# A change to a kernel

A Trainium2 kernel in raw Bass. Each change is traced through the code before it is run; then its result is given, and at the end why.

## The inputs

From the reference program:

~~~python
kernel_name = 'mk_xattn_ffn_d2_seqx_r8_e82ec3'
~~~

The reference program's inputs, by name, type and shape:

~~~text
x: float32 [32, 128, 128]
ctx_1024: float32 [32, 128, 128]
mask_BxS2_bf1: bool [32, 128]
L0_xattn_Wq: float32 [128, 128]
L0_xattn_bq: float32 [128]
L0_xattn_Wk: float32 [128, 128]
L0_xattn_bk: float32 [128]
L0_xattn_Wv: float32 [128, 128]
L0_xattn_bv: float32 [128]
L0_xattn_Wo: float32 [128, 128]
L0_xattn_bo: float32 [128]
L0_ffn_waff: float32 [8, 128]
L0_ffn_W1: float32 [8, 128, 512]
L0_ffn_b1: float32 [8, 512]
L0_ffn_W2: float32 [8, 512, 128]
L0_ffn_b2: float32 [8, 128]
L0_ffn_affinity_threshold: float32 []
L1_xattn_ln1_s: float32 [128]
L1_xattn_ln1_b: float32 [128]
L1_xattn_lnc_s: float32 [128]
L1_xattn_lnc_b: float32 [128]
L1_xattn_Wq: float32 [128, 1024]
L1_xattn_Wkv: float32 [128, 2048]
L1_xattn_null_kv: float32 [2, 64]
L1_xattn_Wo: float32 [1024, 128]
L1_xattn_lno_s: float32 [128]
L1_xattn_lno_b: float32 [128]
L1_ffn_w_gate: float32 [512, 128]
L1_ffn_w_up: float32 [512, 128]
L1_ffn_w_down: float32 [128, 512]
~~~

## The kernel

This version passes the check below. Parts that the changes do not touch are left out, as marked.

~~~python
from contextlib import ExitStack
import concourse.bass as bass
from concourse import mybir
ALU = mybir.AluOpType
ACT = mybir.ActivationFunctionType
BF16 = mybir.dt.bfloat16
F32 = mybir.dt.float32
I32 = mybir.dt.int32
U32 = mybir.dt.uint32
AX_X = mybir.AxisListType.X
P = 128
EPS_BLOCK = 1e-5
# ... lines 13 to 27 left out
def routing_state(nc, space, ctx):
    B, E, G = 32, 8, 8
    def sb(name, shape, dt=F32):
        return space.enter_context(nc.sbuf_tensor("r_" + name, shape, dt))
    def sem(name):
        return ctx.enter_context(nc.semaphore("r_" + name))
    t = dict(
        waffT=sb("waffT", [P, E]), wsq=sb("wsq", [P, E]), wsum=sb("wsum", [P, E]), wn=sb("wn", [P, E]),
        ones=sb("ones_f", [P, P]), ones_b=sb("ones_b", [P, P], BF16), before_t=sb("before_t", [P, P], BF16),
        weight=sb("weight", [P, E]), region=sb("region", [P, E]),
        vpe=sb("vpe", [P, 2]), rs2=sb("rs2", [P, B]), spread=sb("spread", [P, G]), xnorm=sb("xnorm", [P, G]),
        xnT=sb("xnT", [P, 2, P]), num=sb("num", [P, B, E]), den=sb("den", [P, 2, G, E]), aff=sb("aff", [P, B, E]),
# ... lines 40 to 49 stand in the diff
    H = 16
    HD = D // H
    Q4 = 4
    E = 8
    GROUPS = ((0, 8), (8, 16), (16, 24), (24, 28), (28, 32))
    NG = len(GROUPS)
    SPREAD = 2
    group_at = {z - 1: q for q, (a, z) in enumerate(GROUPS)}
    close_at = {z + (7 if q < SPREAD else 4): q for q, (a, z) in enumerate(GROUPS)}
    group_of = {r: q for q, (a, z) in enumerate(GROUPS) for r in range(a, z)}
    SCALE = float(HD) ** -0.5
    LOADS = ((0, 1), (1, 2), (2, 4), (4, 8), (8, 16), (16, 32))
    R = 32
# ... lines 63 to 68 stand in the diff
        return ctx.enter_context(nc.semaphore(name))
    negI, ident, mask4, minus_half, half = consts["negI"], consts["ident"], consts["mask4"], consts["minus_half"], consts["half"]
    cst = consts["ready"]
    wq, wk, wv, wo = (sb(f"l0_w{n}", [P, D]) for n in "qkvo")
    bq, bk = sb("l0_bq", [P, 1]), sb("l0_bk", [P, 1])
    bv, bo_row = sb("l0_bv", [P, 1]), sb("l0_bo", [P, D])
# ... lines 75 to 91 left out
    rt, rsem = route = routing_state(nc, space, ctx)
    w_in = sem("l0_w_in")
# ... lines 94 to 100 left out
    t_done, exp_ready, pv_done = sem("l0_t_done"), sem("l0_exp_ready"), sem("l0_pv_done")
    oev_ready, outp_done, on_ready = sem("l0_oev_ready"), sem("l0_outp_done"), sem("l0_on")
    oT_ready = sem("l0_oT_ready")
    x1_stats = sem("l0_x1_stats")
    xp, yp = psum[:, 0, :], psum[:, 6, :]
    maxp = [psum[:, i, :] for i in (1, 5)]
# ... lines 107 to 113 stand in the diff
        return 3 * b + part if b < 2 else b + 5
    def first_x(b):
        return tp[2][:, 0:S] if b == 1 else xp[:, 0:S]
    def sync_part(sp, after_first_loads):
        def load_x(i):
            a, z = LOADS[i]
            sp.dma_start(x_res[:, a:z, :], x[a:z].rearrange("b p d -> p b d")).then_inc(xc_ld[i] if i else x0_ld, 16)
# ... lines 121 to 138 left out
    def late_loads(sp):
        sp.dma_start(rt["waffT"][:], wr["waffT"]).then_inc(rsem["w_in"], 16)
        sp.dma_start(bo_row[:], w["bo"].partition_broadcast(P)).then_inc(rsem["w_in"], 16)
# ... lines 142 to 151 left out
    def pool_part(g, after_setup, before_loop):
        def x_rsqrt(b, s):
            g.wait_ge(cst, consts["n_ready"])
            g.wait_ge(mv_done, 2 * b + 2)
            nc.gpsimd.tensor_scalar_add(rs[:, s, 0:1], mv[:, s, 1:2], EPS_BLOCK).then_inc(rs_done, 1)
            g.wait_ge(rs_done, 2 * b + 1)
            nc.gpsimd.tensor_tensor(rs[:, s, 1:2], rs[:, s, 0:1], minus_half[:, 0:1], ALU.pow).then_inc(rs_done, 1)
# ... lines 159 to 164 left out
        def x_plus(b, s):
# ... lines 166 to 168 left out
            wait(g, x1_stats, 3 * (b - 2) + 1)
            nc.gpsimd.tensor_tensor(xb[:, s, :], x_res[:, b, :], bo_row[:], ALU.add).then_inc(xb_ready, 1)
        def setup_first():
            nc.gpsimd.memset(rt["zeros"][:], 0.0).then_inc(rsem["set"], 1)
        def setup_rest():
            nc.gpsimd.memset(rt["ones_b"][:], 1.0).then_inc(rsem["set"], 1)
            nc.gpsimd.memset(rt["before_t"][:], 1.0).then_inc(rsem["set"], 1)
            nc.gpsimd.memset(rt["seen"][:, 0, :], 0.0).then_inc(rsem["set"], 1)
            for e in range(E):
                nc.gpsimd.memset(rt["region"][:, e:e + 1], float(e * B * P))
                last = nc.gpsimd.memset(rt["weight"][:, e:e + 1], float(E - e))
# ... lines 180 to 183 left out
        def expert_norms():
            nc.gpsimd.tensor_tensor(rt["wn"][:], rt["wsum"][:], half[:, 0:E], ALU.pow).then_inc(rsem["wn"], 1)
        def route_norm(r):
            g.wait_ge(x1_stats, 3 * r + 3)
            s = slice(r % 2, r % 2 + 1)
            nc.gpsimd.tensor_scalar_add(rt["vpe"][:, s], stats2[:, r, 1:2], EPS_BLOCK).then_inc(rsem["rs2"], 1)
            g.wait_ge(rsem["rs2"], 2 * r + 1)
            nc.gpsimd.tensor_tensor(rt["rs2"][:, r:r + 1], rt["vpe"][:, s], minus_half[:, 0:1], ALU.pow).then_inc(rsem["rs2"], 1)
            if r >= SCALED:
                return
# ... lines 194 to 199 stand in the diff
            spread, xnorm, den = rt["spread"][:, 0:n], rt["xnorm"][:, 0:n], rt["den"][:, q % 2, 0:n, :]
            den_seq, first = rsem["den"], 5 * q
            g.wait_ge(rsem["rs2"], 2 * z)
            nc.gpsimd.tensor_scalar(spread, stats2[:, cols, 1], float(D), None, ALU.mult).then_inc(den_seq, 1)
            g.wait_ge(den_seq, first + 1)
            nc.gpsimd.tensor_tensor(xnorm, spread, half[:, 0:n], ALU.pow).then_inc(den_seq, 1)
            g.wait_ge(den_seq, first + 2)
            nc.gpsimd.tensor_tensor(spread, xnorm, rt["rs2"][:, cols], ALU.mult).then_inc(den_seq, 1)
            g.wait_ge(den_seq, first + 3)
            wait(g, rsem["choice"], 10 * (q - 2) + 7)
            nc.gpsimd.tensor_tensor(den, spread.unsqueeze(2).broadcast_to([P, n, E]),
                                    rt["wn"][:].unsqueeze(1).broadcast_to([P, n, E]), ALU.mult).then_inc(den_seq, 1)
            g.wait_ge(den_seq, first + 4)
            nc.gpsimd.tensor_scalar_add(den, den, 1e-9).then_inc(rsem["den"], 1)
        def scatter(r):
            if r == 0:
                g.wait_ge(rsem["z_out"], 16 * (TILES // ZCHUNK))
            g.wait_ge(rsem["place"], 4 * group_of[r] + 4)
            g.wait_ge(rsem["xn2"], r + 1)
            nc.gpsimd.indirect_dma_start(
                out=dram["xs"], out_offset=bass.IndirectOffsetOnAxis(ap=rt["pos_s"][:, r:r + 1].bitcast(U32), axis=0),
                in_=xn2[:, r, :], in_offset=None).then_inc(rsem["scat"], 16)
# ... lines 222 to 231 left out
        before_loop()
        g.wait_ge(rsem["w_in"], N_O)
        scattered = 0
        for b in range(B):
            if b == 1:
# ... lines 237 to 243 stand in the diff
            if b == 0:
                x_plus(0, 0)
            if b - 2 in group_at:
                denominators(group_at[b - 2])
            located = max([GROUPS[q][1] for c, q in close_at.items() if c < b], default=0)
            for _ in range(1 if b < 24 else 2 if b < 29 else 3):
# ... lines 250 to 260 stand in the diff
        def idle_products(n):
            for _ in range(n):
                nc.tensor.matmul(maxp[0][:, 0:S], ident[:], ident[:], start=True, stop=True)
        def x_transpose(b, s):
            pe.wait_ge(xn_ready, b + 1)
            if b == 2:
                pe.wait_ge(v_ready, 2)
            elif 2 < b < 6:
                pe.wait_ge(qz_ready, b)
            wait(pe, rsem["num"], b - 5)
            nc.tensor.transpose(first_x(b), xn[:, s, :], ident[:]).then_inc(xt_done, 1)
        def route_transpose(r):
            pe.wait_ge(rsem["xn2"], r + 1)
            if r >= LATE:
                pe.wait_ge(mx_ready, 4 * B)
                pe.wait_ge(rsem["xnT"], r)
            else:
                pe.wait_ge(qz_ready, min(r + 6, B))
            if r == B - 5:
                pe.wait_ge(rsem["num"], r)
            nc.tensor.transpose(xnp[r >= LATE], xn2[:, r, :], ident[:]).then_inc(rsem["xnt"], 1)
        def projections(b, s):
# ... lines 283 to 287 left out
            kp, qp, vp = (first_k[b], first_q[b], first_v[b]) if b < 2 else (xp, xp, xp)
# ... lines 289 to 295 left out
        def expert_sums():
            pe.wait_ge(rsem["wsq"], 2)
            pe.wait_ge(v_ready, 1)
            pe.wait_ge(rsem["w_in"], N_O)
            nc.tensor.matmul(yp[:, S:2 * S], bv[:].to_broadcast([P, P]), wo[:], start=True, stop=True)
            nc.tensor.matmul(yp[:, 0:E], rt["ones"][:], rt["wsq"][:], start=True, stop=True).then_inc(rsem["wsum_done"], 1)
        def affinity(r):
            pe.wait_ge(rsem["xnT"], r + 1)
            if r >= LATE:
                pe.wait_ge(mx_ready, 4 * B)
                pe.wait_ge(rsem["num"], r)
            elif r + 4 in close_at:
                pe.wait_ge(rsem["place"], 4 * close_at[r + 4] + 1)
            nc.tensor.matmul(nump[r >= LATE], rt["xnT"][:, r % 2, :], rt["waffT"][:], start=True, stop=True).then_inc(rsem["num_done"], 1)
        def places(q):
            a, z = GROUPS[q]
            n = z - a
            at_, rows = placep[:, 0:n * E], rt["tcrb"]
            pe.wait_ge(rsem["choice"], 10 * q + 7)
            pe.wait_ge(rsem["set"], 8)
            if q < SPREAD:
                pe.wait_ge(rsem["xnT"], z + 4)
            elif z + 5 <= B:
                pe.wait_ge(rsem["xnT"], z + 1)
# ... lines 320 to 328 stand in the diff
                nc.tensor.matmul(placep[:, E * (j + 1):E * n], rt["ones_b"][:], rows[:, a + j:a + j + 1, :].broadcast_to([P, n - 1 - j, E]),
# ... lines 330 to 335 stand in the diff
                pe.wait_ge(qz_ready, 1)
            elif u == 0 and b < 5:
                pe.wait_ge(qz_ready, b + 1)
            wait(pe, mx_ready, 4 * b + 2 * u)
            for j in range(Q4):
# ... lines 341 to 361 left out
        def values(b):
            wait(pe, x1_stats, 3 * (b - 1) + 1)
            if b == 0:
                pe.wait_ge(rsem["wsum"], 2)
            for k in range(4):
                pe.wait_ge(exp_ready, 4 * b + k + 1)
# ... lines 368 to 371 left out
        def back_transposes(b, s):
            pe.wait_ge(oev_ready, b + 1)
# ... lines 374 to 376 left out
        def o_transpose(b, s):
            pe.wait_ge(on_ready, 2 * b + 2)
            nc.tensor.transpose(yp[:, 0:S], on[:], ident[:]).then_inc(outp_done, 1)
        def output(b, s):
            if b == 0:
                pe.wait_ge(rsem["w_in"], N_O)
            pe.wait_ge(oT_ready, b + 1)
            nc.tensor.matmul(yp[:, S:2 * S], oT[:], wo[:], start=True, stop=True).then_inc(outp_done, 1)
        pe.wait_ge(cst, 2)
        idle_products(7)
        pe.wait_ge(cst, consts["n_ready"])
# ... lines 388 to 397 left out
        for b in range(B):
# ... lines 399 to 411 left out
            if b >= 4:
                affinity(b - 4)
# ... lines 414 to 430 left out
        affinity(B - 4)
        back_transposes(B - 1, 1)
        route_transpose(B - 3)
        places(NG - 2)
        affinity(B - 3)
        o_transpose(B - 1, 1)
        output(B - 1, 1)
        route_transpose(B - 2)
        expert_sums_part(0, 1)
# ... lines 440 to 450 stand in the diff
        def clear(c):
            act.dma_start(xs_rows[c].rearrange("p (r n) -> p r n", r=4),
                          rt["zeros"][:].unsqueeze(1).broadcast_to([P, 4, 704])).then_inc(rsem["z_out"], 16)
        def x_copy(b, s):
            act.wait_ge(xt_done, b + 1)
# ... lines 456 to 458 left out
        def route_copy(r):
            act.wait_ge(rsem["xnt"], r + 1)
            wait(act, rsem["num_done"], r - 1)
            nc.scalar.copy(rt["xnT"][:, r % 2, :], xnp[r >= LATE]).then_inc(rsem["xnT"], 1)
        def k_copy(b, s):
# ... lines 464 to 467 left out
            nc.scalar.activation(kT[:, b % 3, :], (first_k[b] if b < 2 else xp)[:, S:2 * S], ACT.Identity, bias=bk[:], scale=1.0).then_inc(kT_ready, 1)
        def v_copy(b, s):
# ... lines 470 to 473 left out
            nc.scalar.copy(v[:, b % 4, :, 0:HD], (first_v[b] if b < 2 else xp)[:, 3 * S:4 * S].rearrange("p (h d) -> p h d", h=H)).then_inc(v_ready, 1)
        def exps(b, s, k):
            act.wait_ge(t_done, 4 * b + k + 1)
            wait(act, pv_done, 4 * b + k - 3)
            nc.scalar.activation(pT[:, k, :], tp[k], ACT.Exp, scale=SCALE).then_inc(exp_ready, 1)
        def pv_copy(b, s):
            act.wait_ge(pv_done, 4 * b + 4)
            wait(act, outp_done, 3 * (b - 2) + 1)
            nc.scalar.copy(oev[:, s, :], yp).then_inc(oev_ready, 1)
        def o_copy(b, s):
            act.wait_ge(outp_done, 3 * b + 2)
            wait(act, outp_done, 3 * b)
            nc.scalar.copy(oT[:], yp[:, 0:S]).then_inc(oT_ready, 1)
        act.wait_ge(cst, consts["n_ready"])
        nc.scalar.activation(rt["ones"][:], ident[:], ACT.Identity, bias=1.0, scale=0.0).then_inc(rsem["wsq"], 1)
# ... lines 489 to 494 left out
        act.wait_ge(rsem["w_in"], N_O)
        nc.scalar.activation(rt["wsq"][:], rt["waffT"][:], ACT.Square).then_inc(rsem["wsq"], 1)
        for b in range(B):
            s, first, more = b % 2, b == 0, b + 2 < B
# ... lines 499 to 522 left out
    def vector_part(dve):
        def x_stats(b, s):
            x_loaded(dve, b)
            nc.vector.bn_stats(bn[:, s, :], x_res[:, b, :]).then_inc(mv_done, 1)
# ... lines 527 to 529 left out
        def x_norm(b, s):
            dve.wait_ge(rs_done, 2 * b + 2)
            nc.vector.tensor_scalar(xn[:, s, :], x_res[:, b, :], mv[:, s, 0:1], rs[:, s, 1:2],
                                    ALU.subtract, ALU.mult).then_inc(xn_ready, 1)
        def q_spread(b, s):
            if b == 0:
                dve.wait_ge(cst, consts["n_ready"])
# ... lines 537 to 539 left out
                dve.wait_ge(v_ready, b + 1)
            wait(dve, t_done, 4 * (b - 2))
            nc.vector.scalar_tensor_tensor(
                out=qz[:, b % 3, :, :], in0=(first_q[b] if b < 2 else xp)[:, 2 * S:3 * S].unsqueeze(1).broadcast_to([P, Q4, S]), scalar=bq[:],
                in1=mask4[:].unsqueeze(2).broadcast_to([P, Q4, S]), op0=ALU.add, op1=ALU.mult).then_inc(qz_ready, 1)
# ... lines 545 to 554 stand in the diff
            cols, n, seq, first = slice(a, z), z - a, rsem["choice"], 10 * q
            aff, tmp = rt["aff"][:, cols, :], rt["tmp"][:, 0:n, :]
            dve.wait_ge(seq, first + 1)
            dve.wait_ge(rsem["num"], z)
            nc.vector.tensor_tensor(aff, rt["num"][:, cols, :], tmp, ALU.mult).then_inc(seq, 1)
            dve.wait_ge(seq, first + 2)
            nc.vector.tensor_reduce(rt["mval"][:, cols], aff, AX_X, ALU.max).then_inc(seq, 1)
        def choose_score(q):
            a, z = GROUPS[q]
            cols, n, seq, first = slice(a, z), z - a, rsem["choice"], 10 * q
            aff, tmp, score, shape = rt["aff"][:, cols, :], rt["tmp"][:, 0:n, :], rt["score"][:, 0:n, :], [P, z - a, E]
            dve.wait_ge(seq, first + 3)
            nc.vector.tensor_tensor(tmp, aff, rt["mval"][:, cols].unsqueeze(2).broadcast_to(shape), ALU.is_equal).then_inc(seq, 1)
            dve.wait_ge(seq, first + 4)
            dve.wait_ge(rsem["set"], 7)
            nc.vector.tensor_tensor(score, tmp, rt["weight"][:].unsqueeze(1).broadcast_to(shape), ALU.mult).then_inc(seq, 1)
        def choose_expert(q):
            a, z = GROUPS[q]
            cols, n, seq, first = slice(a, z), z - a, rsem["choice"], 10 * q
            score, smax, shape = rt["score"][:, 0:n, :], rt["smax"][:, 0:n], [P, z - a, E]
            dve.wait_ge(seq, first + 5)
            nc.vector.tensor_reduce(smax, score, AX_X, ALU.max).then_inc(seq, 1)
            dve.wait_ge(seq, first + 6)
            nc.vector.tensor_tensor(rt["tcrb"][:, cols, :], score, smax.unsqueeze(2).broadcast_to(shape), ALU.is_equal).then_inc(seq, 1)
        def choose_seen(q):
            a, z = GROUPS[q]
            cols, n, seq, first = slice(a, z), z - a, rsem["choice"], 10 * q
            score, smax, tcr, shape = rt["score"][:, 0:n, :], rt["smax"][:, 0:n], rt["tcr"][:, cols, :], [P, z - a, E]
            nc.vector.tensor_tensor(tcr, score, smax.unsqueeze(2).broadcast_to(shape), ALU.is_equal).then_inc(seq, 1)
            dve.wait_ge(seq, first + 8)
            nc.vector.tensor_reduce(rt["gsum"][:], tcr.rearrange("p b e -> p e b"), AX_X, ALU.add).then_inc(seq, 1)
# ... lines 586 to 592 stand in the diff
            choose_seen(q)
        def choose_spread(q, part):
            if part == 0:
                choose_reciprocal(q)
            elif part == 1:
                choose_affinity(q)
            elif part == 2:
                choose_score(q)
            elif part == 3:
                choose_expert(q)
            elif part == 4:
                choose_seen(q)
        def locate_rows(q):
            a, z = GROUPS[q]
            cols, n, seq, first = slice(a, z), z - a, rsem["place"], 4 * q
            place = rt["place"][:, 0:n, :]
            dve.wait_ge(rsem["place_done"], q + 1)
            nc.vector.tensor_tensor(place, placep[:, 0:n * E].rearrange("p (b e) -> p b e", e=E),
                                    rt["region"][:].unsqueeze(1).broadcast_to([P, n, E]), ALU.add).then_inc(seq, 1)
            dve.wait_ge(seq, first + 1)
            nc.vector.tensor_tensor(place, place, rt["tcr"][:, cols, :], ALU.mult).then_inc(seq, 1)
        def locate_position(q):
            a, z = GROUPS[q]
            cols, n, seq, first = slice(a, z), z - a, rsem["place"], 4 * q
            dve.wait_ge(seq, first + 2)
            nc.vector.tensor_reduce(rt["posf"][:, cols], rt["place"][:, 0:n, :], AX_X, ALU.add).then_inc(seq, 1)
            dve.wait_ge(seq, first + 3)
# ... lines 620 to 629 left out
        def normalise(b, s):
            dve.wait_ge(outp_done, 3 * b + 1)
            o3 = yp.rearrange("p (h c) -> p h c", h=H)
# ... lines 633 to 635 left out
            nc.vector.tensor_tensor(on[:].rearrange("p (h d) -> p h d", h=H), o3[:, :, 0:HD],
                                    rden[:].unsqueeze(2).broadcast_to([P, H, HD]), ALU.mult).then_inc(on_ready, 1)
        def residual(b, s):
            dve.wait_ge(outp_done, 3 * b + 3)
            dve.wait_ge(xb_ready, b + 1)
            nc.vector.tensor_tensor(x_res[:, b, :], yp[:, S:2 * S], xb[:, s, :], ALU.add).then_inc(x1_stats, 1)
        def residual_stats(b, s):
            dve.wait_ge(x1_stats, 3 * b + 1)
# ... lines 644 to 653 stand in the diff
        x_stats(1, 1)
        x_norm(1, 1)
        q_spread(0, 0)
        q_spread(1, 1)
        maxima(0, 0, 0)
# ... lines 659 to 663 left out
        for b in range(B):
# ... lines 665 to 669 left out
            if b == 0:
                dve.wait_ge(rsem["wsum_done"], 1)
                nc.vector.tensor_copy(rt["wsum"][:], yp[:, 0:E]).then_inc(rsem["wsum"], 1)
                nc.vector.tensor_tensor(bo_row[:], yp[:, S:2 * S], bo_row[:], ALU.add).then_inc(rsem["wsum"], 1)
# ... lines 674 to 684 left out
            if b - 4 in group_at and SPREAD <= group_at[b - 4] < NG - 2:
                choose(group_at[b - 4])
            for q in range(SPREAD):
                choose_spread(q, b - GROUPS[q][1] - 2)
# ... lines 689 to 695 left out
            if b == B - 1:
                residual_stats(b - 1, 1 - s)
                route_scale(b - 2)
                choose(NG - 2)
            elif b >= 1:
# ... lines 701 to 704 left out
        normalise(B - 1, 1)
        route_scale(B - 2)
        locate(NG - 2)
        num_copy(B - 3)
        residual(B - 1, 1)
# ... lines 710 to 732 stand in the diff
            nc.gpsimd.affine_select(out=c[name][:], in_=c[name][:], compare_op=ALU.not_equal, fill=fill, base=0,
                                    pattern=[[-1, P]], channel_multiplier=1).then_inc(ready, 1)
        nc.gpsimd.affine_select(out=c["mask"][:], in_=c["mask"][:], compare_op=ALU.is_ge, fill=0.0, base=0,
                                pattern=[[-8, 16]], channel_multiplier=1).then_inc(ready, 1)
        g.wait_ge(ready, 5)
        nc.gpsimd.affine_select(out=c["mask"][:], in_=c["mask"][:], compare_op=ALU.is_ge, fill=0.0, base=7,
                                pattern=[[8, 16]], channel_multiplier=-1).then_inc(ready, 1)
        g.wait_ge(ready, 6)
        nc.gpsimd.tensor_tensor(c["mask4"][:], c["mask"][:, 0:4], c["mask"][:, 4:8], ALU.add).then_inc(ready, 1)
        for i in (2, 3):
            g.wait_ge(ready, 5 + i)
            nc.gpsimd.tensor_tensor(c["mask4"][:], c["mask4"][:], c["mask"][:, 4 * i:4 * i + 4], ALU.add).then_inc(ready, 1)
    c["n_ready"] = 9
    c["pool_part"] = pool_part
# ... lines 747 to 754 left out
def expert_block(nc, ctx, space, consts, w, psum, dram, route, l0, pos_g):
    B, D = 32, P
    E, F = 8, 512
    FC = F // P
    G = 4
    NG = B // G
    CAP_S, CAP_MIN = 256, 4
    NT = B + E - 1
    XT, YT, WT = 6, 4, 3
# ... lines 764 to 766 left out
    def sb(name, shape, dt=F32):
        return space.enter_context(nc.sbuf_tensor("e_" + name, shape, dt))
    def sem(name):
        return ctx.enter_context(nc.semaphore("e_" + name))
    rt, rsem = route
# ... lines 772 to 798 left out
    w_in, p_set = sem("w_in"), sem("p_set")
    dc_read, steps = sem("dc_read"), sem("steps")
    from_dve, from_pe, from_act = sem("from_dve"), sem("from_pe"), sem("from_act")
    LIST, CDS, SUM, LOGIT, PARTS, POS = 1, 2, 3, 4, 5, 6
# ... lines 803 to 817 left out
    def sync_weights(sp):
# ... lines 819 to 821 left out
        sp.dma_start(b2_row[:], w["b2"].partition_broadcast(P)).then_inc(w_in, 16)
        sp.dma_start(thr[:], w["thr"].partition_broadcast(P)).then_inc(w_in, 16)
        sp.dma_start(tile_no[:], w["tile_no"]).then_inc(w_in, 16)
    def sync_part(sp):
# ... lines 826 to 830 left out
        sp.wait_ge(rsem["scat"], 16 * B)
# ... lines 832 to 838 left out
    def pool_setup(g):
# ... lines 840 to 846 left out
    def pool_part(g, layer1_setup):
# ... lines 848 to 865 left out
    def sums_part(pe, first, end):
        if first == 0:
            pe.wait_ge(w_in, N_W)
            pe.wait_ge(from_act, GELU_B1)
            pe.wait_ge(*l0["exp_done"])
# ... lines 871 to 880 left out
    def tensor_part(pe, layer1_setup):
        layer1_setup.tensor(pe, l0["exp_done"], l0["done"], (dc_read, 2))
        pe.wait_ge(from_dve, LIST)
        pe.wait_ge(*l0["actp_free"])
        pe.wait_ge(*l0["pv_free"])
# ... lines 886 to 910 left out
        def affinity_sum():
            layer1_setup.wait_banks(pe, 2)
            pe.wait_ge(from_dve, SUM)
            pe.wait_ge(*l0["done"])
# ... lines 915 to 947 left out
    def scalar_part(act, layer1_setup):
# ... lines 949 to 955 left out
        def gelu(i):
# ... lines 957 to 959 left out
            for c in range(FC):
                last = nc.scalar.activation(hT[:, s, c * P:(c + 1) * P], psum[:, 1 + s, c * P:(c + 1) * P], ACT.Gelu,
                                            bias=w1t[:, slot, F + c:F + c + 1], scale=1.0)
# ... lines 963 to 965 left out
        for i in range(NT):
# ... lines 967 to 969 left out
            if i == 4:
                act.wait_ge(from_dve, LOGIT)
                nc.scalar.activation(red[:, 2:3], red[:, 1:2], ACT.Tanh, scale=0.5).then_inc(from_act, 1)
# ... lines 973 to 984 left out
    def vector_part(dve, layer1_setup):
        seq = Chain(dve, steps)
        dve.wait_ge(w_in, N_W)
        dve.wait_ge(p_set, 4)
        def floor(dst, src, whole, above):
            seq.then(nc.vector.tensor_copy(whole, src))
# ... lines 991 to 996 stand in the diff
        nc.vector.tensor_scalar(skip[:], nt[:], -1.0, float(B), ALU.mult, ALU.add)
        seq.then(nc.vector.tensor_reduce(last_tile[:], sums[:], AX_X, ALU.add))
        seq.then(nc.vector.tensor_tensor(cmp[:], last_tile[0:1, 0:E - 1].unsqueeze(1).broadcast_to([1, NT, E - 1]),
                                             tile_no[:, 0:NT].unsqueeze(2).broadcast_to([1, NT, E - 1]), ALU.is_le))
        nc.vector.tensor_reduce(eidf[:], cmp[:], AX_X, ALU.add)
        seq.then(nc.vector.tensor_tensor(jump[:], cmp[:], skip[0:1, 0:E - 1].unsqueeze(1).broadcast_to([1, NT, E - 1]), ALU.mult))
# ... lines 1003 to 1013 left out
        nc.vector.tensor_tensor(CD[:], Cc[:].unsqueeze(1).broadcast_to([P, E, D]), Dc[:], ALU.subtract).then_inc(from_dve, 1)
# ... lines 1015 to 1032 left out
            seq.then(nc.vector.tensor_tensor(rt["num"][:], rt["tcr"][:], shift[:].unsqueeze(1).broadcast_to([P, B, E]), ALU.mult))
            seq.then(nc.vector.tensor_reduce(posz[:], rt["num"][:], AX_X, ALU.add))
# ... lines 1035 to 1045 left out
        def spread_affinity(q):
            dve.wait_ge(rank_pe, 2 * q + 1)
            nc.vector.tensor_tensor(aT[:], partsT.unsqueeze(1).broadcast_to([K3, G, P]),
                                    consts["mask4"][0:K3, 0:G].unsqueeze(2).broadcast_to([K3, G, P]), ALU.mult).then_inc(aT_ready, 1)
        def own_distance(q):
            dve.wait_ge(rank_pe, 2 * q + 2)
            nc.vector.tensor_tensor(dd[:], rank.rearrange("p (b t) -> p b t", b=G),
                                    rt["mval"][:, G * q:G * q + G].unsqueeze(2).broadcast_to([P, G, P]), ALU.subtract).then_inc(cnt_seq, 1)
# ... lines 1054 to 1063 left out
        def gather_rows():
            dve.wait_ge(cnt_seq, 4 * NG)
# ... lines 1066 to 1117 left out
    return dict(sync_weights=sync_weights, sync=sync_part, pool_setup=pool_setup, gpsimd=pool_part, tensor=tensor_part,
                sums=sums_part, scalar_setup=scalar_setup, scalar=scalar_part, vector=vector_part,
                done=[(yt_done, NT), (zero_out, 16), (from_dve, POS)] + [(y_out[s], 16 * len(range(s, NT, YT))) for s in range(YT)])
def attention_ffn_block(nc, ctx, consts, w, wff, early, x_res, psum, before, gathered, out):
    B, S, D, F = 32, P, P, 512
    FC = F // P
    H, HD = 16, 64
# ... lines 1125 to 1127 left out
    G = P // H
    M = 1.5 * 2.0 ** 23
    FLOOR = 1e-5
    def sb(name, shape, dt=F32):
        return ctx.enter_context(nc.sbuf_tensor("a_" + name, shape, dt))
    def fb(name, shape, dt=F32):
        return ctx.enter_context(nc.sbuf_tensor("f_" + name, shape, dt))
    def sem(name):
        return ctx.enter_context(nc.semaphore("a_" + name))
    def fsem(name):
        return ctx.enter_context(nc.semaphore("f_" + name))
    negI, ident, identb, minus_half = consts["negI"], consts["ident"], consts["identb"], consts["minus_half"]
    Wq, Wk, Wo = early["Wq"], early["Wk"], early["Wo"]
    Wv = sb("Wv", [P, H * HD])
    nk_row, nv_row, nv_col = sb("nk_row", [P, HD]), sb("nv_row", [P, HD]), sb("nv_col", [P, 1])
    lift, lift_col, null_out = sb("lift", [P, 1]), sb("lift_col", [P, 1]), sb("null_out", [P, D])
    s1, b1, sc_, bc = sb("s1", [P, 1]), sb("b1", [P, 1]), sb("sc", [P, 1]), sb("bc", [P, 1])
    so_row, bo_row = sb("so_row", [P, D]), sb("bo_row", [P, D])
    mask8, mask_col = sb("mask8", [P, B], mybir.dt.uint8), sb("mask_col", [P, B])
    mrow8, mask_row = sb("mrow8", [P, B, S], mybir.dt.uint8), sb("mask_row", [P, B, S], BF16)
    cin = sb("cin", [P, 2, D])
    wf = fb("wf", [P, 3, F])
    bn = sb("bn", [P, 2, 2, 6])
    mv = sb("mv", [P, 2, 2, 2])
    rs, rt = sb("rs", [P, 2, 2]), sb("rt", [P, 2, 2])
# ... lines 1153 to 1179 left out
    w_in, p_set, setup_done = sem("w_in"), sem("p_set"), sem("setup_done")
# ... lines 1181 to 1192 left out
    t_done, exp_ready, pn_ready = sem("t_done"), sem("exp_ready"), sem("pn_ready")
# ... lines 1194 to 1198 left out
    f_in, wsum_done, wsum_all, w_seq = (fsem(n) for n in ("w_in", "wsum_done", "wsum_all", "w_seq"))
# ... lines 1200 to 1242 left out
    def sync_early(sp):
        sp.dma_start(Wq[:], w["Wq"].rearrange("d (n f) -> d n f", n=NP)).then_inc(w_in, 16)
        sp.dma_start(Wk[:], w["Wk"].rearrange("d (n f) -> d n f", n=NP)).then_inc(w_in, 16)
        sp.dma_start(Wo[:], w["Wo"].rearrange("(n p) d -> p n d", p=P)).then_inc(w_in, 16)
    def sync_weights(sp):
# ... lines 1248 to 1265 stand in the diff
            sp.dma_start(cin[:, b % 2, :], w["ctx"][b]).then_inc(cin_ld[b % 2], 16)
        def store(f):
            sp.wait_ge(x4_ready, f + 1)
            sp.dma_start(out[f], x4[:, f % 2, :]).then_inc(stored[f % 2], 16)
        def spread(b):
# ... lines 1271 to 1278 left out
            for half in range(2):
                for e in range(2):
                    rows = r_rows.rearrange("(e a i) q -> a e (i q)", a=2, e=2)[half, e]
                    sp.dma_start(r_all[e * HD:(e + 1) * HD, half, :], rows.partition_broadcast(HD)).then_inc(r_spread[half], 16)
        def turn_h(f):
            sp.wait_ge(hq_ready, f + 1)
            wait(sp, down_done, f)
            sp.dma_start_transpose(hqT[:].rearrange("p (c q) -> p c q", c=FC), hq[:]).then_inc(hq_in, 16)
# ... lines 1287 to 1301 left out
    def pool_setup(g):
        nc.gpsimd.memset(mx[:], 0.0).then_inc(p_set, 1)
    def pool_part(g):
# ... lines 1305 to 1310 left out
        def residual(b):
            slot_wait(g, y_in, b)
            nc.gpsimd.tensor_tensor(x_res[:, b, :], x_res[:, b, :], y[:, b, :], ALU.add).then_inc(x2_ready, 1)
# ... lines 1314 to 1318 left out
        def first_rsqrt(b):
# ... lines 1320 to 1322 left out
            nc.gpsimd.tensor_tensor(rs[:, b, 0:1], rt[:, b, 0:1], minus_half[:, 0:1], ALU.pow).then_inc(rs_ready, 1)
        def rsqrt(b):
# ... lines 1325 to 1330 left out
            nc.gpsimd.tensor_tensor(rs[:, s, :], rt[:, s, :], minus_half[:, 0:2], ALU.pow).then_inc(rs_ready, 1)
        def mask_columns(b):
            wait(g, sums_done, b - 1)
            nc.gpsimd.tensor_copy(mask_sel[:, b % 2, :, :].rearrange("p i m -> p (i m)")[:, ::(Q4 + 1) * G],
                                  mask_col[:, b:b + 1].broadcast_to([P, Q4])).then_inc(sel_ready, 1)
# ... lines 1336 to 1339 left out
        def out_rsqrt(b):
# ... lines 1341 to 1344 left out
            nc.gpsimd.tensor_tensor(rso[:, 1:2], rso[:, 0:1], minus_half[:, 0:1], ALU.pow).then_inc(rso_ready, 1)
        def x_plus(b):
            g.wait_ge(x2_ready, b + 1)
            wait(g, x3_stats, 5 * (b - 1) + 3)
            nc.gpsimd.tensor_tensor(xb[:], x_res[:, b, :], bo_row[:], ALU.add).then_inc(xb_ready, 1)
        def block_rsqrt(f):
            g.wait_ge(x3_stats, 5 * f + 5)
            nc.gpsimd.tensor_scalar_add(vpe[:], ag3[:, f % 2, 1:2], EPS_BLOCK).then_inc(rs3_ready, 1)
            g.wait_ge(rs3_ready, 2 * f + 1)
            nc.gpsimd.tensor_tensor(rs3[:, f % 2:f % 2 + 1], vpe[:], minus_half[:, 0:1], ALU.pow).then_inc(rs3_ready, 1)
# ... lines 1355 to 1425 left out
    class Setup:
# ... lines 1427 to 1447 left out
        def vector(self, dve):
# ... lines 1449 to 1460 left out
            for half in range(2):
                first, width = Q4 * G * half, Q4 * G
# ... lines 1463 to 1485 left out
        def context_rsqrt(self, g):
# ... lines 1487 to 1489 left out
            nc.gpsimd.tensor_tensor(rs[:, :, 1], rt[:, :, 1], minus_half[:, 0:2], ALU.pow).then_inc(pool_rs, 1)
# ... lines 1491 to 1501 left out
        def context_copy(self, act, b):
# ... lines 1503 to 1508 left out
            nc.scalar.activation(cT[:], setup_bank[:, b * S:(b + 1) * S], ACT.Identity, bias=1.0, scale=1.0).then_inc(cT_ready, 1)
# ... lines 1510 to 1512 left out
        def weight_magnitudes(self, dve):
            dve.wait_ge(f_in, 3 * 16)
# ... lines 1515 to 1817 left out
    def scalar_part(act):
# ... lines 1819 to 1847 left out
        def null_exp(b):
            act.wait_ge(row_ready, 2 * b + 2)
            wait(act, den_ready, b)
            nc.scalar.activation(pnT[:], mxT[:, 1, :], ACT.Exp, scale=SCALE).then_inc(pn_ready, 1)
# ... lines 1852 to 1863 left out
        def gate_tanh(f):
# ... lines 1865 to 1867 left out
            nc.scalar.activation(th[:], gate_of[f], ACT.Tanh, scale=sgh[:, f % 2:f % 2 + 1]).then_inc(th_ready, 1)
        def h_scale(f):
# ... lines 1870 to 1873 left out
            nc.scalar.activation(ht[:], h[:], ACT.Identity, scale=hr[:], bias=big_m[:]).then_inc(ht_ready, 1)
# ... lines 1875 to 1931 left out
    def vector_part(dve):
        def stats(b):
# ... lines 1934 to 1937 left out
            nc.vector.bn_stats(bn[:, s, 0, :], x_res[:, b, :]).then_inc(x2_stats, 1)
# ... lines 1939 to 1942 left out
        def first_stats(b):
            dve.wait_ge(x2_ready, b + 1)
            nc.vector.bn_stats(bn[:, b, 0, :], x_res[:, b, :]).then_inc(x2_stats, 1)
            dve.wait_ge(x2_stats, 5 + 2 * b)
            nc.vector.bn_aggr(mv[:, b, 0, :], bn[:, b, 0, :]).then_inc(x2_stats, 1)
        def first_norm(b):
            dve.wait_ge(x2_stats, 6 + 2 * b)
            dve.wait_ge(rs_ready, b + 1)
            nc.vector.tensor_scalar(xn[:, b, :], x_res[:, b, :], mv[:, b, 0, 0:1], rs[:, b, 0:1], ALU.subtract, ALU.mult).then_inc(xcn_ready, 1)
# ... lines 1952 to 1998 left out
        def out_norm(b):
# ... lines 2000 to 2002 left out
            nc.vector.tensor_tensor(on2[:], on[:], so_row[:], ALU.mult).then_inc(x3_stats, 1)
            dve.wait_ge(x3_stats, 5 * b + 2)
            dve.wait_ge(xb_ready, b + 1)
            nc.vector.tensor_tensor(x_res[:, b, :], on2[:], xb[:], ALU.add).then_inc(x3_stats, 1)
            dve.wait_ge(x3_stats, 5 * b + 3)
            nc.vector.bn_stats(bn3[:], x_res[:, b, :]).then_inc(x3_stats, 1)
# ... lines 2009 to 2011 left out
        def weight_signs(i):
            n = 4 + 2 * i
            dve.wait_ge(w_seq, n)
            nc.vector.tensor_scalar(wt[:], wf[:, i, :], wrec[:, i:i + 1], M, ALU.mult, ALU.add).then_inc(w_seq, 1)
            dve.wait_ge(w_seq, n + 1)
            nc.vector.tensor_scalar(wf[:, i, :], wt[:], -M, -1.0, ALU.add, ALU.max).then_inc(w_seq, 1)
# ... lines 2018 to 2021 left out
        def quantise_x(f):
            s, n = slice(f % 2, f % 2 + 1), 4 * f
            dve.wait_ge(rs3_ready, 2 * f + 2)
            nc.vector.tensor_scalar(fxn[:], x_res[:, f, :], ag3[:, f % 2, 0:1], rs3[:, s], ALU.subtract, ALU.mult).then_inc(fx_seq, 1)
# ... lines 2026 to 2061 left out
        def finish(f):
# ... lines 2063 to 2066 left out
            nc.vector.scalar_tensor_tensor(out=x4[:, f % 2, :], in0=down_of[f][:, 0:D], scalar=hd[:, f % 2:f % 2 + 1],
                                           in1=x_res[:, f, :], op0=ALU.mult, op1=ALU.add).then_inc(x4_ready, 1)
# ... lines 2069 to 2124 left out
        h_range(f + 1)
        gate_multiply(f + 2)
        multiply(f + 2)
        h_range(f + 2)
        finish(f)
# ... lines 2130 to 2136 stand in the diff
    B = 32
    tiles = 264
    dram = dict(xs=nc.dram_tensor("sorted_x", (tiles * P, P), F32, kind="Internal").ap(),
                ys=nc.dram_tensor("sorted_y", (40 * P, P), F32, kind="Internal").ap())
    with ExitStack() as ctx:
        def sb(name, shape, dt=F32):
            return ctx.enter_context(nc.sbuf_tensor(name, shape, dt))
        x_res = sb("x_res", [P, B, P])
        stats2 = sb("stats2", [P, B, 2])
        xy = sb("xy", [P, B, P])
        pos_g = sb("pos_g", [P, B], I32)
        psum = ctx.enter_context(nc.psum_tensor("psum", [P, 8, 512], F32))
        y_in = [ctx.enter_context(nc.semaphore(f"y_in{s}")) for s in range(2)]
        consts = make_consts(nc, ctx)
# ... lines 2151 to 2153 left out
        with ExitStack() as layer0:
            l0 = attention_routing_block(nc, ctx, layer0, consts, d["x"], d["ctxT"],
                                         {n: d["L0_" + n] for n in ("Wq", "Wk", "Wv", "Wo", "bq", "bk", "bv", "bo")},
                                         dict(waffT=d["E_waffT"]), x_res, xy, stats2, psum, dram)
            route = l0["route"]
            early["ones"] = route[0]["ones"][:]
            ex = expert_block(nc, ctx, layer0, consts,
                              {n: d["E_" + n] for n in ("W1b", "W2", "b1T", "b2", "thr", "tile_no")},
                              psum, dram, route, l0, pos_g)
        af = attention_ffn_block(nc, ctx, consts,
                                 {n[2:]: t for n, t in d.items() if n.startswith("A_")} | dict(ctx=d["ctx"]),
                                 {n: d["F_" + n] for n in ("gateT", "upT", "downT")}, early,
                                 x_res, psum, ex["done"],
                                 dict(y=xy, sems=y_in, pos_g=pos_g, src=dram["ys"], ready=ex["done"]), out)
        block = ctx.enter_context(nc.Block())
        @block.sync
        def _(sp):
            l0["sync"](sp, lambda: ex["sync_weights"](sp))
            sp.wait_ge(*l0["half_done"])
            af["sync_early"](sp)
            sp.wait_ge(*l0["done"])
            af["sync_weights"](sp)
            ex["sync"](sp)
            for q in ex["done"]:
                sp.wait_ge(*q)
            af["sync"](sp)
        @block.gpsimd
        def _(g):
            consts["pool_part"](g)
            l0["gpsimd"](g, lambda: ex["pool_setup"](g), lambda: af["pool_setup"](g))
            ex["gpsimd"](g, af["setup"])
            af["gpsimd"](g)
        @block.tensor
        def _(pe):
            l0["tensor"](pe, lambda first, end: ex["sums"](pe, first, end))
            ex["tensor"](pe, af["setup"])
            af["tensor"](pe)
# ... lines 2191 to 2196 stand in the diff
        def _(dve):
            l0["vector"](dve)
            ex["vector"](dve, af["setup"])
            af["vector"](dve)
def kernel(x, ctx_1024, mask_BxS2_bf1, L0_xattn_Wq, L0_xattn_bq, L0_xattn_Wk, L0_xattn_bk, L0_xattn_Wv, L0_xattn_bv,
# ... lines 2202 to 2212 left out
    B, S, D = x.shape
    E, F = L0_ffn_b1.shape
    mask = plain(mask_BxS2_bf1).view(np.uint8)
# ... lines 2216 to 2218 left out
    arrays = dict(
# ... lines 2220 to 2240 left out
~~~

## The check

Each version is built for the chip and then run in the instruction-level simulator with its race detector on. The run must end, and the outputs must be finite and agree with the reference within bounds. A version can fail by a data race, a semaphore race, a deadlock, NaN or inf, wrong values, a read of memory that it has not written, or a refusal by the build. The simulator fills memory that was never written with NaN and refuses most reads of bytes that still belong to an earlier tile. The race detector takes semaphore waits and drains, with what follows from them, as order. Queue order serves between TensorE's matmuls and transposes, except in the row-tile case below; on another engine it does not order a compute instruction's write after an earlier compute instruction's read, whatever the distance. It also counts as data races, when nothing orders them, two engines on one PSUM bank and 32-partition quadrant, reads included; two matmuls from different row tiles of one tiling mode into one bank and quadrant; and two Pool instructions in which different Q7 cores both read or both write the same 16 partitions, the cores being counted from each operand's start partition. A wait on an engine's compute instruction covers its earlier compute instructions. Most reads of SBUF or PSUM bytes last written under another tensor's name are refused, padding included.

## Change 1, to the kernel above

~~~diff
--- before.py
+++ after.py
@@ -40,10 +40,11 @@
         mval=sb("mval", [P, B]), tmp=sb("tmp", [P, G, E]), score=sb("score", [P, G, E]), smax=sb("smax", [P, G]),
         tcr=sb("tcr", [P, B, E]), tcrb=sb("tcrb", [P, B, E], BF16), gsum=sb("gsum", [P, E]),
         seen=sb("seen", [P, 6, E], BF16),
+        spans=sb("spans", [P, 4, 2]), roots=sb("roots", [P, 4, 2]), last_spread=sb("last_spread", [P, 4]),
         place=sb("place", [P, G, E]), posf=sb("posf", [P, B]), pos_s=sb("pos_s", [P, B], I32),
         zeros=sb("zeros", [P, 704]))
     s = {n: sem(n) for n in ("w_in", "set", "wsq", "wsum_done", "wsum", "wn", "rs2", "den", "xn2", "xnt", "xnT",
-                             "num_done", "num", "choice", "place_done", "place", "z_out", "scat")}
+                             "num_done", "num", "choice", "place_done", "place", "z_out", "scat", "spans", "roots", "last_den")}
     return t, s
 def attention_routing_block(nc, ctx, space, consts, x, ctxT, w, wr, x_res, xn2, stats2, psum, dram):
     B, S, D = x.shape
@@ -63,6 +64,7 @@
     TILES, ZCHUNK = 264, 22
     SCALED = 27
     LATE = 28
+    PAIRED = GROUPS[-1][0]
     def sb(name, shape, dt=F32):
         return space.enter_context(nc.sbuf_tensor(name, shape, dt))
     def sem(name):
@@ -107,7 +109,7 @@
     tp = [psum[:, i, :] for i in (2, 3, 4, 7)]
     xnp, nump = (xp[:, 0:S], maxp[0][:, 0:S]), (xp[:, S:S + E], maxp[1][:, 0:E])
     placep = xp[:, S + 64:S + 64 + 8 * E]
-    countp = xp[:, S + 16:S + 16 + E]
+    countp = yp[:, 3 * S:3 * S + E]
     first_k, first_q, first_v = (tp[0], tp[2]), (tp[1], tp[3]), (yp, xp)
     N_W, N_O = 6 * 16, 3 * 16
     def projected(b, part):
@@ -194,6 +196,10 @@
             g.wait_ge(rsem["rs2"], 2 * r + 2)
             nc.gpsimd.tensor_scalar(xn2[:, r, :], x_res[:, r, :], stats2[:, r, 0:1], rt["rs2"][:, r:r + 1],
                                     ALU.subtract, ALU.mult).then_inc(rsem["xn2"], 1)
+        def paired_roots(r):
+            i = r - PAIRED
+            g.wait_ge(rsem["spans"], i + 1)
+            nc.gpsimd.tensor_tensor(rt["roots"][:, i, :], rt["spans"][:, i, :], consts["pair"][:, 0, :], ALU.pow).then_inc(rsem["roots"], 1)
         def denominators(q):
             a, z = GROUPS[q]
             cols, n = slice(a, z), z - a
@@ -237,7 +243,9 @@
                 expert_norms()
             if b >= 1:
                 x_plus(b, b % 2)
-            if b >= 2:
+            if b - 2 >= PAIRED:
+                paired_roots(b - 2)
+            elif b >= 2:
                 route_norm(b - 2)
             if b + 4 < B:
                 x_norm(b + 4, b % 2)
@@ -250,11 +258,10 @@
                 if scattered < located:
                     scatter(scattered)
                     scattered += 1
-        route_norm(B - 2)
+        paired_roots(B - 2)
         scatter(scattered)
         scattered += 1
-        route_norm(B - 1)
-        denominators(NG - 1)
+        paired_roots(B - 1)
         for r in range(scattered, B):
             scatter(r)
     def tensor_part(pe, expert_sums_part):
@@ -320,9 +327,6 @@
             else:
                 pe.wait_ge(rsem["num"], z)
             wait(pe, rsem["choice"], 10 * (q - 1) + 10)
-            if q == NG - 1:
-                pe.wait_ge(rsem["choice"], 10 * q + 10)
-                nc.tensor.matmul(countp, rt["ones_b"][:], rt["seen"][:, q + 1, :], start=True, stop=True)
             nc.tensor.matmul(at_, rt["before_t"][:], rows[:, a:z, :].rearrange("p b e -> p (b e)"),
                              start=True, stop=False, skip_group_check=True)
             for j in range(n - 1):
@@ -330,6 +334,9 @@
                                  start=False, stop=False, skip_group_check=True)
             nc.tensor.matmul(at_, rt["ones_b"][:], rt["seen"][:, q:q + 1, :].broadcast_to([P, n, E]),
                              start=False, stop=True, skip_group_check=True).then_inc(rsem["place_done"], 1)
+            if q == NG - 1:
+                pe.wait_ge(rsem["choice"], 10 * q + 10)
+                nc.tensor.matmul(countp, rt["ones_b"][:], rt["seen"][:, q + 1, :], start=True, stop=True).then_inc(rsem["place_done"], 1)
         def max_scores(b, u):
             if u == 0 and b == 0:
                 pe.wait_ge(kT_ready, 1)
@@ -440,11 +447,10 @@
         affinity(B - 2)
         expert_sums_part(1, 2)
         route_transpose(B - 1)
+        affinity(B - 1)
         expert_sums_part(2, 3)
-        affinity(B - 1)
-        expert_sums_part(3, 5)
         places(NG - 1)
-        expert_sums_part(5, E)
+        expert_sums_part(3, E)
     def scalar_part(act, after_exps):
         scalar_loads(act)
         xs_rows = dram["xs"].rearrange("(c p n) d -> c p (n d)", p=P, n=ZCHUNK)
@@ -545,10 +551,22 @@
         def num_copy(r):
             dve.wait_ge(rsem["num_done"], r + 1)
             nc.vector.tensor_copy(rt["num"][:, r, :], nump[r >= LATE]).then_inc(rsem["num"], 1)
+        def last_denominators():
+            n, seq, den = B - PAIRED, rsem["last_den"], rt["den"][:, (NG - 1) % 2, 0:B - PAIRED, :]
+            dve.wait_ge(rsem["roots"], n)
+            nc.vector.tensor_tensor(rt["last_spread"][:], rt["roots"][:, :, 0], rt["roots"][:, :, 1], ALU.mult).then_inc(seq, 1)
+            dve.wait_ge(seq, 1)
+            nc.vector.tensor_tensor(den, rt["last_spread"][:].unsqueeze(2).broadcast_to([P, n, E]),
+                                    rt["wn"][:].unsqueeze(1).broadcast_to([P, n, E]), ALU.mult).then_inc(seq, 1)
+            dve.wait_ge(seq, 2)
+            nc.vector.tensor_scalar(den, den, 1e-9, None, ALU.add).then_inc(seq, 1)
         def choose_reciprocal(q):
             a, z = GROUPS[q]
             n, seq = z - a, rsem["choice"]
-            dve.wait_ge(rsem["den"], 5 * q + 5)
+            if q < NG - 1:
+                dve.wait_ge(rsem["den"], 5 * q + 5)
+            else:
+                dve.wait_ge(rsem["last_den"], 3)
             nc.vector.reciprocal(rt["tmp"][:, 0:n, :], rt["den"][:, q % 2, 0:n, :]).then_inc(seq, 1)
         def choose_affinity(q):
             a, z = GROUPS[q]
@@ -586,7 +604,8 @@
             dve.wait_ge(seq, first + 9)
             nc.vector.tensor_tensor(rt["seen"][:, q + 1, :], rt["seen"][:, q, :], rt["gsum"][:], ALU.add).then_inc(seq, 1)
         def choose(q):
-            choose_reciprocal(q)
+            if q < NG - 1:
+                choose_reciprocal(q)
             choose_affinity(q)
             choose_score(q)
             choose_expert(q)
@@ -644,10 +663,19 @@
             nc.vector.bn_stats(bn2[:, s, :], x_res[:, b, :]).then_inc(x1_stats, 1)
             dve.wait_ge(x1_stats, 3 * b + 2)
             nc.vector.bn_aggr(stats2[:, b, :], bn2[:, s, :]).then_inc(x1_stats, 1)
+            if b >= PAIRED:
+                dve.wait_ge(x1_stats, 3 * b + 3)
+                nc.vector.scalar_tensor_tensor(out=rt["spans"][:, b - PAIRED, :], in0=consts["pair"][:, 1, :], scalar=stats2[:, b, 1:2],
+                                               in1=consts["pair"][:, 2, :], op0=ALU.mult, op1=ALU.add).then_inc(rsem["spans"], 1)
         def route_scale(r):
-            dve.wait_ge(rsem["rs2"], 2 * r + 2)
+            if r < PAIRED:
+                dve.wait_ge(rsem["rs2"], 2 * r + 2)
+                scale = rt["rs2"][:, r:r + 1]
+            else:
+                dve.wait_ge(rsem["roots"], r - PAIRED + 1)
+                scale = rt["roots"][:, r - PAIRED, 0:1]
             dve.wait_ge(rsem["xn2"], r)
-            nc.vector.tensor_scalar(xn2[:, r, :], x_res[:, r, :], stats2[:, r, 0:1], rt["rs2"][:, r:r + 1],
+            nc.vector.tensor_scalar(xn2[:, r, :], x_res[:, r, :], stats2[:, r, 0:1], scale,
                                     ALU.subtract, ALU.mult).then_inc(rsem["xn2"], 1)
         x_stats(0, 0)
         x_norm(0, 0)
@@ -710,23 +738,29 @@
         residual_stats(B - 1, 1)
         num_copy(B - 2)
         route_scale(B - 1)
+        last_denominators()
+        choose_reciprocal(NG - 1)
         num_copy(B - 1)
         choose(NG - 1)
         locate(NG - 1)
     return dict(sync=sync_part, gpsimd=pool_part, tensor=tensor_part, scalar=scalar_part, vector=vector_part,
-                done=(x1_stats, 3 * B), half_done=(x1_stats, 3 * (B // 2)), exp_done=(exp_ready, 4 * B), pv_free=(oev_ready, B), actp_free=(rsem["xnT"], B), countp=countp, route=route)
+                done=(x1_stats, 3 * B), half_done=(x1_stats, 3 * (B // 2)), exp_done=(exp_ready, 4 * B), pv_free=(oev_ready, B), actp_free=(rsem["xnT"], B), countp=countp, groups=NG, route=route)
 def make_consts(nc, ctx):
     def sb(name, shape, dt=F32):
         return ctx.enter_context(nc.sbuf_tensor(name, shape, dt))
     ready = ctx.enter_context(nc.semaphore("consts_ready"))
     c = dict(ready=ready, ident=sb("ident", [P, P]), negI=sb("negI", [P, P], BF16), identb=sb("identb", [P, P], BF16),
-             mask=sb("head_rows", [P, 16]), mask4=sb("group_rows", [P, 4]), minus_half=sb("minus_half", [P, 32]), half=sb("half", [P, 32]))
+             mask=sb("head_rows", [P, 16]), mask4=sb("group_rows", [P, 4]), minus_half=sb("minus_half", [P, 32]), half=sb("half", [P, 32]),
+             pair=sb("pair", [P, 3, 2]))
     def pool_part(g):
         nc.gpsimd.memset(c["ident"][:], 0.0)
         nc.gpsimd.memset(c["negI"][:], 0.0)
         nc.gpsimd.memset(c["identb"][:], 0.0)
         nc.gpsimd.memset(c["minus_half"][:], -0.5)
         nc.gpsimd.memset(c["half"][:], 0.5)
+        for i, (first, second) in enumerate(((-0.5, 0.5), (1.0, float(P)), (EPS_BLOCK, 0.0))):
+            nc.gpsimd.memset(c["pair"][:, i, 0:1], first)
+            nc.gpsimd.memset(c["pair"][:, i, 1:2], second)
         nc.gpsimd.memset(c["mask"][:], 1.0).then_inc(ready, 1)
         g.wait_ge(ready, 1)
         for name, fill in (("ident", 1.0), ("negI", -1.0), ("identb", 1.0)):
@@ -991,6 +1025,7 @@
             seq.then(nc.vector.tensor_copy(dst, whole))
             seq.then(nc.vector.tensor_tensor(above, dst, src, ALU.is_gt))
             seq.then(nc.vector.tensor_tensor(dst, dst, above, ALU.subtract))
+        dve.wait_ge(rsem["place_done"], l0["groups"] + 1)
         seq.then(nc.vector.tensor_scalar(ne[:], l0["countp"], float(P - 1), 1.0 / P, ALU.add, ALU.mult))
         floor(nt[:], ne[:], nti[:], nth[:])
         seq.then(nc.vector.tensor_tensor(sums[:], tri[:], nt[:].unsqueeze(1).broadcast_to([P, E, E]), ALU.mult))
@@ -1248,18 +1283,19 @@
         sp.dma_start(Wv[:], w["Wv"]).then_inc(w_in, 16)
         for t, n in ((s1, "ln1_s"), (b1, "ln1_b"), (sc_, "lnc_s"), (bc, "lnc_b")):
             sp.dma_start(t[:], w[n].rearrange("(d a) -> d a", a=1)).then_inc(w_in, 16)
-        sp.dma_start(so_row[:], w["lno_s"].partition_broadcast(P)).then_inc(w_in, 16)
-        sp.dma_start(bo_row[:], w["lno_b"].partition_broadcast(P)).then_inc(w_in, 16)
-        sp.dma_start(mask8[:], w["maskT"]).then_inc(w_in, 16)
-        sp.dma_start(mrow8[:], w["mask"].partition_broadcast(P)).then_inc(w_in, 16)
-        sp.dma_start(nk_row[:], w["nk"].partition_broadcast(P)).then_inc(w_in, 16)
-        sp.dma_start(nv_row[:], w["nv"].partition_broadcast(P)).then_inc(w_in, 16)
         sp.dma_start(nv_col[:], w["nv2"]).then_inc(w_in, 16)
         for b in range(2):
             sp.dma_start(cin[:, b, :], w["ctx"][b]).then_inc(cin_ld[b], 16)
-        sp.dma_start(wf[:, 0, :], wff["gateT"]).then_inc(f_in, 16)
-        sp.dma_start(wf[:, 1, :], wff["upT"]).then_inc(f_in, 16)
-        sp.dma_start(wf[:, 2, :].rearrange("p (c d) -> p c d", c=FC), wff["downT"].rearrange("(c p) d -> p c d", p=P)).then_inc(f_in, 16)
+    def scalar_weights(act):
+        act.dma_start(mask8[:], w["maskT"]).then_inc(w_in, 16)
+        act.dma_start(mrow8[:], w["mask"].partition_broadcast(P)).then_inc(w_in, 16)
+        act.dma_start(so_row[:], w["lno_s"].partition_broadcast(P)).then_inc(w_in, 16)
+        act.dma_start(bo_row[:], w["lno_b"].partition_broadcast(P)).then_inc(w_in, 16)
+        act.dma_start(nk_row[:], w["nk"].partition_broadcast(P)).then_inc(w_in, 16)
+        act.dma_start(nv_row[:], w["nv"].partition_broadcast(P)).then_inc(w_in, 16)
+        act.dma_start(wf[:, 0, :], wff["gateT"]).then_inc(f_in, 16)
+        act.dma_start(wf[:, 1, :], wff["upT"]).then_inc(f_in, 16)
+        act.dma_start(wf[:, 2, :].rearrange("p (c d) -> p c d", c=FC), wff["downT"].rearrange("(c p) d -> p c d", p=P)).then_inc(f_in, 16)
     def sync_part(sp):
         def context(b):
             sp.wait_ge(xcn_ready, b - 1)
@@ -2130,7 +2166,7 @@
         h_round(f + 2)
         finish(f + 1)
         finish(f + 2)
-    return dict(sync_early=sync_early, sync_weights=sync_weights, sync=sync_part, pool_setup=pool_setup, gpsimd=pool_part, tensor=tensor_part,
+    return dict(sync_early=sync_early, sync_weights=sync_weights, scalar_weights=scalar_weights, sync=sync_part, pool_setup=pool_setup, gpsimd=pool_part, tensor=tensor_part,
                 setup=Setup(),
                 scalar=scalar_part, vector=vector_part)
 def two_layers(nc, d, out):
@@ -2191,6 +2227,8 @@
         @block.scalar
         def _(act):
             l0["scalar"](act, lambda: ex["scalar_setup"](act))
+            act.wait_ge(*l0["done"])
+            af["scalar_weights"](act)
             ex["scalar"](act, af["setup"])
             af["scalar"](act)
         @block.vector
~~~

### Trace

1. Hunks in order.
- Routing state: adds `spans` [P,4,2], `roots` [P,4,2], `last_spread` [P,4] and semaphores `spans`, `roots`, `last_den`.
- `PAIRED = GROUPS[-1][0]` = 28. `countp` moves from bank 0 to bank 6, columns 384 to 391.
- Pool: `paired_roots(r)` replaces `route_norm` for r = 28 to 31, and `denominators(4)` is gone.
- PE: the count matmul follows the group's place matmuls and increments `place_done`. `affinity(B-1)` and the expert sums are reordered.
- DVE: `last_denominators`, a branch in `choose_reciprocal`, `choose` without reciprocal for q = 4, a spans instruction in `residual_stats`, and a branch in `route_scale`.
- `consts["pair"]` [P,3,2] gets six memsets. The expert block waits on `place_done`.
- Nine loads move from the SP queue to the ACT queue behind `l0["done"]`.

2. Values. The pair rows are [-0.5, 0.5], [1, 128] and [1e-5, 0]. The spans instruction gives in0 * var + in1 = [var + 1e-5, 128 var]. The pow gives [rsqrt(var + eps), sqrt(128 var)]. The old `denominators` computed (var * D)^0.5 * rs2, then times `wn`, plus 1e-9. `last_spread` is `roots[:, :, 0] * roots[:, :, 1]`, followed by the same product and addition. The arithmetic agrees.

3. Who writes `pair` before its first read? The memsets stand before the mask memset that increments `ready`, all on Pool. DVE waits for `cst` at `n_ready` in `q_spread(0, 0)`, and Pool does so in `x_rsqrt`. Those increments follow the memsets, and a wait on an engine's compute instruction covers its earlier compute instructions. All six memsets start at partition 0, so each Q7 core keeps its own partitions.

4. Spans and roots by number.
- r=28: DVE waits `x1_stats` 87, writes `spans[:,0,:]`, spans=1. Pool waits for 1, writes `roots[:,0,:]`, roots=1.
- r=29 is the same with 2. At r=31 the values are `x1_stats` 96, spans=4, roots=4.

Each slot is written once, so nothing is overwritten under a reader. `route_scale(28)` waits roots 1 and `route_scale(31)` waits 4. r = 27 is not paired: it still waits `rs2` 56, and Pool calls `route_norm(27)` at b=29 through the `elif`. `denominators(3)` at b=29 waits `rs2` 2*28 = 56, which is met. Trips b=30 and 31 run roots 28 and 29, and the tail runs 30 and 31.

5. Does the removed Pool wait `x1_stats` 96 leave something open? Spans=4 is incremented by a DVE instruction issued after DVE itself waited for 96, so Pool keeps that order. Printed waits on `rsem["den"]` at 25 existed only in `choose_reciprocal(4)`, which now takes `last_den` 3. Readers of `rs2` columns 28 to 31 in left-out lines cannot be seen.

6. `last_denominators` writes `den` slot 4 % 2 = 0. Its last reader is `choose_reciprocal(2)` on DVE. Queue order alone would not serve for this write after a read, but `choose_affinity(2)` waits choice 21, which that reciprocal increments. Pool's slot 0 writes for q=2 end at den 15, which DVE waited for. `wn` is written on Pool long before roots=4. The chain 1, 2, 3 on `last_den` orders spread, product, in-place add and reciprocal.

7. The reciprocal for q=4 writes `tmp[:, 0:4]` and makes choice 41. Is choice already 40? `choose(NG-2)` runs at b=31 with increments 31 to 40, on the same engine and earlier. The last reader of `tmp` there is the score product, whose increment 35 is waited for by `choose_expert(3)`. `choose(4)` skips a second reciprocal, so the ten increments stay ten.

8. Places for q=4. PE waits choice 47, set 8, num 32 and choice 40. The place matmuls bring `place_done` to 5. PE then waits for choice 50, which DVE reaches in `choose_seen(4)` before `locate(4)`, so there is no cycle. The count matmul makes 6. `locate_rows(4)` waits for 5 and the expert block for `l0["groups"] + 1` = 6. Could the count matmul meet DVE's read of `placep`? That is bank 0 and the count is bank 6.

9. Bank 6 before the count: the last reader is `residual(B-1, 1)` on DVE, before choice 41, so choice 50 covers it. ACT's `o_copy(31)` is covered through `oT_ready` 32. `start=True` clears only bank 6 bits, where no group is open.

10. Bank 6 after the count. DVE reads it after `locate(4)`. `expert_sums_part(3, E)` runs on PE meanwhile. Its first part waits for `exp_done` and not for the residual, so the printed waits suggest the score banks, but lines 871 to 880 are left out. `layer1_setup.tensor` also runs before `from_dve` LIST is waited for; its banks are left out as well. Whether it touches bank 6 while DVE reads the count is the largest open point.

11. PE order: `affinity(31)` needs xnT 32, `mx_ready` 128 and num 31. `num_copy(30)` stands before `route_scale(31)` on DVE, whose result `route_transpose(31)` already needed. The ACT copy of 31 waits xnt 32 and num_done 30. Everything is available without the expert sums. `affinity(31)` writes bank 5, whose last reader `num_copy(30)` is covered by num 31.

12. Moved loads. ACT waits for `x1_stats` 96, the same guard SP had. ACT's share of block 31, `oT` included, is issued before that wait, so no cycle forms. A wait for a partial w_in count would be weakened by the split; those lines are left out. Issue order on SP was never completion order, so a full count is what such a wait needs. The Trainium skill's page on DMA allows plain copies from ACT.

13. Overlays. These destinations reuse layer-0 bytes. The new tiles move later layer-0 tensors up by about 80 bytes, and a live tensor could slide under an early load. The full layout is not printed. The growth itself is about a hundred bytes per partition.

14. Operand rules: the spans instruction reads SBUF inputs starting at partition 0, and its scalar is [P,1]. Pool's pow takes SBUF only. The strided `roots[:, :, 0]` is [P,4], matching `last_spread`. All are legal.

15. Weighing. No printed line gives a fault. The riskiest new access is DVE's read of `countp` in bank 6, whose write is closed by `dve.wait_ge(rsem["place_done"], l0["groups"] + 1)`. What remains is possible rather than shown: a PE setup write into bank 6 ahead of LIST, which would be a data race if nothing orders it against DVE's read, and a shifted overlay. The forecast is a pass.

Verdict before the run: it passes the check (chance of passing: 73 in 100).

### Result

The version passed the check. It also gave the right result on a Trainium2 chip.

## Why change 1 passed

A near version failed with a data race:

~~~text
PsumBankConflict: PSUM bank conflict (core 0): PE WRITE(psum) and the earlier DVE READ(psum) both use PSUM bank 0, partitions 0-31, and nothing orders them: the earlier instruction is DVE instruction #499 and engine PE is only synchronized with DVE instructions through #498.
Prior Instruction I-16953 : DVE TensorTensor wait:S[r_place_done]>=5 out=[dt.float32@r_place_set:[[64, 128], [1, 32]]] in=[dt.float32@psum_set+192:[[4096, 128], [1, 32]], dt.float32@r_region_set:[[8, 128], [0, 4], [1, 8]]] op=AluOpType.add  update:S[r_place]++1
[cut]
~~~

From that version to this one:

~~~diff
--- before.py
+++ after.py
@@ -110,5 +110,5 @@
     xnp, nump = (xp[:, 0:S], maxp[0][:, 0:S]), (xp[:, S:S + E], maxp[1][:, 0:E])
     placep = xp[:, S + 64:S + 64 + 8 * E]
-    countp = xp[:, S + 16:S + 16 + E]
+    countp = yp[:, 3 * S:3 * S + E]
     first_k, first_q, first_v = (tp[0], tp[2]), (tp[1], tp[3]), (yp, xp)
     N_W, N_O = 6 * 16, 3 * 16
~~~

The likeliest break was the count matmul, now issued after the last group's place matmuls. PE waits for `pe.wait_ge(rsem["choice"], 10 * q + 10)`, that is 50, and DVE's increment to 50 comes before `locate(NG - 1)`. The place matmuls have already raised `place_done` to 5, so DVE may be in `locate_rows(4)` reading `placep` in bank 0 while PE issues the count. No PE wait covers that read.

`countp = yp[:, 3 * S:3 * S + E]` keeps it right: the write goes to bank 6, columns 384 to 391. Bank 6's last DVE reader, `residual(B - 1, 1)`, precedes choice 50.

The near version kept `countp` in `xp`, bank 0. Its message names the DVE add with `r_place_done>=5`, reading `psum_set+192`, which is `placep` (128 + 64). PE is synchronised only through #498, likely the choice-50 add, and the read is #499. The write itself is cut from the message, but the one line that differs moves only `countp`, and the only printed PE instruction that writes it is the count matmul.

In the kernel before the change the count matmul stood ahead of the place matmuls, so `place_done` 5 could not come before it.

The deciding rule is in the message and in the skill's PSUM page: two engines on one bank and quadrant need an order, even at different columns. The new count is read only after `dve.wait_ge(rsem["place_done"], l0["groups"] + 1)`, 6.

The trace in hindsight. The forecast was right. Step 8 decided it, by asking whether the count matmul could meet the `placep` read and closing it on bank 0 against bank 6; step 9 closed bank 6's earlier users. Recounted: `place_done` 5 then 6, choice 41 to 50, roots 4, loads 9 + 6 = 15. Step 15 names the `place_done` wait as the riskiest access; that closes the count's own read, while the near version broke on the bank choice. Step 10 rested on left-out lines and a guess about the score banks; steps 5, 12 and 13 also left doubts in unprinted lines. The simulator's pass settles the setup writes near bank 6, the partial `w_in` waits and the shifted overlay for the checker, and the chip run gave the right result.

To carry over. When a matmul moves behind the increment that releases another engine's PSUM read, check that its output lies in another bank or quadrant than that read, or that a wait covers the read; different columns of the bank are not enough.
